# A change to a kernel

A Trainium2 kernel in raw Bass. Each change is traced through the code before it is run; then its result is given, and at the end why.

## The inputs

From the reference program:

~~~python
kernel_name = 'mk_gnn_preln_d1_gnn_r8_cac31f'
_drawn_inputs = setup_inputs
def setup_inputs(seed: int=0):
    np.random.seed(seed)
    _w = jnp.asarray
    def _rec_inputs():
        import jax
        import jax.numpy as jnp
        _gk = jax.random.key(seed)
        x = -0.0003713 + 1 * jax.random.normal(jax.random.fold_in(_gk, 1), (6250, 128), jnp.float32)
        _s = jax.random.randint(jax.random.fold_in(_gk, 2), (50000,), 0, 6250, jnp.int32)
        _d = jax.random.randint(jax.random.fold_in(_gk, 3), (50000,), 0, 6250, jnp.int32)
        _loop = jnp.arange(6250, dtype=jnp.int32)
        src = jnp.concatenate([_s, _d, _loop])
        dst = jnp.concatenate([_d, _s, _loop])
        _o = jnp.argsort(dst, stable=True)
        src = src[_o]
        dst = dst[_o]
        edge_type_8 = jax.random.randint(jax.random.fold_in(_gk, 12), (106250,), 0, 8, jnp.int32)
        return (x, src, dst, edge_type_8)
    x, src, dst, edge_type_8 = _rec_inputs()
    def _L0_gnn_setup():
        import jax, jax.numpy as jnp
        import numpy as np
        N_NODES = 12500
        N_EDGES = 75000
        DIM = 128
        NUM_RELS = 8
        key = jax.random.key(seed)
        k_x, k_ei, k_et, k_w, k_root = jax.random.split(key, 5)
        x = jax.random.normal(k_x, (N_NODES, DIM), dtype=jnp.float32)
        edge_index = jax.random.randint(k_ei, (2, N_EDGES), 0, N_NODES, dtype=jnp.int64)
        edge_type = jax.random.randint(k_et, (N_EDGES,), 0, NUM_RELS, dtype=jnp.int64)
        W = jax.random.normal(k_w, (NUM_RELS, DIM, DIM), dtype=jnp.float32) * 0.05
        W_root = jax.random.normal(k_root, (DIM, DIM), dtype=jnp.float32) * 0.05
        bias = jnp.zeros((DIM,), dtype=jnp.float32)
        return {'x': x, 'W': W, 'W_root': W_root, 'bias': bias, 'edge_index': edge_index, 'edge_type': edge_type}
    _L0_gnn_all = _L0_gnn_setup()
    _L0_gnn_in = {k: v for k, v in _L0_gnn_all.items() if k in ('W', 'W_root', 'bias')}
    del _L0_gnn_all
    return {'x': x, 'src': src, 'dst': dst, 'edge_type_8': edge_type_8, 'L0_gnn_W': _L0_gnn_in['W'], 'L0_gnn_W_root': _L0_gnn_in['W_root'], 'L0_gnn_bias': _L0_gnn_in['bias']}
def setup_inputs(seed=0):
    import zlib
    import numpy as np
    out = dict(_drawn_inputs(seed))
    spreads = {'L0_gnn_bias': (0.0, 0.1)}
    factors = {}
    for name, (base, spread) in spreads.items():
        noise = np.random.default_rng([zlib.crc32(name.encode()), seed]).standard_normal(out[name].shape)
        drawn = base * np.exp(spread * noise) if base else spread * noise
        out[name] = jnp.asarray(drawn.astype(out[name].dtype))
    for name, factor in factors.items():
        out[name] = (out[name] * factor).astype(out[name].dtype)
    return out
~~~

## The kernel

This version passes the check below. Parts that the changes do not touch are left out, as marked.

~~~python
from contextlib import ExitStack
from math import ceil, floor, sqrt
import numpy as np
import concourse.bass as bass
from concourse import mybir
P = 128
F = 128
R = 8
N = 6250
E = 106250
WHOLE = 48
SPARE = 5
RAW = P + SPARE
TILES = WHOLE + ceil((E - WHOLE * P) / RAW)
GT = 3
GROUPS = 5
IT = GT * GROUPS
BLK = 116
ITERS = ceil(TILES / IT)
BLOCKS = ceil(N / BLK)
LAG = 2
GALL = ceil(TILES / GT)
ENDG = (ITERS - 1) * GROUPS
LASTB = range(BLOCKS - LAG - 1, BLOCKS)
ENDB = LASTB[0] - 1
ENDI = ITERS - 2
EARLY = ENDI * GROUPS
LASTN = N - (BLOCKS - 1) * BLK
LC = N // P
REST = N - P * LC
REST_CUTS = (0, REST // 16 * 16, REST)
NORM_CUTS = [0, 4] + list(range(10, 47, 6)) + [LC + 1]
NORM_STEPS = len(NORM_CUTS) - 1
LOADS = 6
CH = BLOCKS // LOADS
BLK_CUTS = (0, BLK // 16 * 16, BLK)
# ... lines 37 to 39 left out
RC = 126
RG = RC // GT
CHUNKS = ceil(TILES / RC)
ROWS_L = TILES - (CHUNKS - 1) * RC
PAD_DST = N
PAD_TYPE = 31
# ... lines 46 to 51 stand in the diff
    a, b = j * NODES_PER_TILE, (j + 1) * NODES_PER_TILE
# ... lines 53 to 66 stand in the diff
STATICS = LAG + 5
ZERO_CUTS = [0, 3200, 4800, 6400, 8000, 2 * R * (SPAN + WINN)]
ZERO_STEPS = len(ZERO_CUTS) - 1
H_STORES = 16 * (NORM_STEPS + len(REST_CUTS) - 1)
NODE_BITS = 13
NOWHERE = 1023
HOLE = float(NOWHERE << NODE_BITS)
LOOPS = 16
SLOTS = 32
ABOVE = 4096.0
LOOP_FLAG = 1024.0
PARTS = ((0, 1), (1, 2), (3, 2), (5, 2))
# ... lines 79 to 83 left out
def rgcn(nc, x, src, dst, etype, w, w_root, bias, out):
    f32, bf16, i32 = mybir.dt.float32, mybir.dt.bfloat16, mybir.dt.int32
    ALU, ACT, AX = mybir.AluOpType, mybir.ActivationFunctionType, mybir.AxisListType
    table = nc.dram_tensor("h_table", [N, F], f32, kind="Internal").ap()
    sums = nc.dram_tensor("segment_sums", [TRASH + P, VW], f32, kind="Internal").ap()
    with ExitStack() as ctx:
        def sb(name, shape, dt=f32):
            return ctx.enter_context(nc.sbuf_tensor(name, shape, dt))
        def pb(name, shape, dt=f32):
            return ctx.enter_context(nc.psum_tensor(name, shape, dt))
        def sem(name):
            return ctx.enter_context(nc.semaphore(name))
        x_all = sb("x_all", [P, BLOCKS, F])
# ... lines 97 to 109 left out
        e_rows_i = sb("e_rows_i", [RC, 3, CHUNKS, RAW + 1], i32)
# ... lines 111 to 127 left out
        top = sb("top", [RC, CHUNKS, SLOTS])
        words_i = sb("words_i", [P, 2 * RC], i32)
        key_i = sb("key_i", [P, 2 * RC], i32)
        src_i = sb("src_i", [P, CHUNKS * RC], i32)
        key_f = sb("key_f", [P, CHUNKS * RC])
        loop_key = sb("loop_key", [GT * SLOTS, CHUNKS * RG])
# ... lines 134 to 143 stand in the diff
        own_part = sb("own_part", [P, R, BLK])
        cnt_row = sb("cnt_row", [1, R, BLK])
# ... lines 146 to 155 stand in the diff
        ident = sb("ident", [P, P])
        ones = sb("ones", [P, P])
        ones_bf = sb("ones_bf", [P, P], bf16)
        flags_bf = sb("flags_bf", [GT * SLOTS, P], bf16)
        iota = sb("iota", [P, WIN])
# ... lines 161 to 183 left out
        g_x = sb("g_x", [P, F])
        g_out = sb("g_out", [P, F])
# ... lines 186 to 188 left out
        g_eq = sb("g_eq", [P, P])
        g_low = sb("g_low", [P, P])
        g_before = sb("g_before", [P, P])
        g_col = sb("g_col", [P, 3])
        g_row = sb("g_row", [P, 1])
# ... lines 194 to 201 stand in the diff
        edges_in = [sem("src_in"), sem("dst_in"), sem("type_in")]
        x_in = [sem(f"x_in{c}") for c in range(NORM_STEPS)]
        pads, ident_made, iota_made, laps_made, low_made, rows_made = (
            sem("pads"), sem("ident_made"), sem("iota_made"), sem("laps_made"), sem("low_made"), sem("rows_made"))
        eps_made, ones_made, zeros_made, ring_cleared, top_made = (
            sem("eps_made"), sem("ones_made"), sem("zeros_made"), sem("ring_cleared"), sem("top_made"))
        table_loaded = sem("table_loaded")
        stats_done, aggr_done, std_ready, rstd_done, norm_ready = (
            sem("stats_done"), sem("aggr_done"), sem("std_ready"), sem("rstd_done"), sem("norm_ready"))
        h_ready, h_stored = sem("h_ready"), sem("h_stored")
        t_stats_done, t_aggr_done, t_std_ready, t_rstd_done, t_norm_ready, t_h_ready = (
            sem("t_stats_done"), sem("t_aggr_done"), sem("t_std_ready"), sem("t_rstd_done"), sem("t_norm_ready"), sem("t_h_ready"))
        h_blocks_in, x_blocks_in = sem("h_blocks_in"), sem("x_blocks_in")
        src0_f, dst_conv, type_conv, src_conv = sem("src0_f"), sem("dst_conv"), sem("type_conv"), sem("src_conv")
        src0_T, heads_ready, base_T, laps_T = sem("src0_T"), sem("heads_ready"), sem("base_T"), sem("laps_T")
        src0_i, base_ready, minus_base_ready = sem("src0_i"), sem("base_ready"), sem("minus_base_ready")
        laps_ready, at_ready, near_step = sem("laps_ready"), sem("at_ready"), sem("near_step")
        off_step, prep_step = sem("off_step"), sem("prep_step")
        word_low = sem("word_low")
        words_full, words_T, words_sb, key_i_ready, src_ready, key_ready = (
            sem("words_full"), sem("words_T"), sem("words_sb"), sem("key_i_ready"), sem("src_ready"), sem("key_ready"))
        top_full, loops_T, loop_key_ready = sem("top_full"), sem("loops_T"), sem("loop_key_ready")
        idx_ready, onehot_ready, loophot_ready = sem("idx_ready"), sem("onehot_ready"), sem("loophot_ready")
        gathered = [sem(f"gathered{j}") for j in range(2 * IT)]
        group_summed, group_added = sem("group_summed"), sem("group_added")
        passed = sem("passed")
        fold_done, summed, cnt_taken, slot_clear = sem("fold_done"), sem("summed"), sem("cnt_taken"), sem("slot_clear")
        own_h, own_T, own_sb, own_part_made, blk_made = (
# ... lines 230 to 236 stand in the diff
        g_idx_ready, g_gathered, g_keys, g_spread = sem("g_idx_ready"), sem("g_gathered"), sem("g_keys"), sem("g_spread")
        g_eq_ready, g_summed, g_put_ready, g_put_written = (
            sem("g_eq_ready"), sem("g_summed"), sem("g_put_ready"), sem("g_put_written"))
        g_in, g_sums_in, g_means, g_T = sem("g_in"), sem("g_sums_in"), sem("g_means"), sem("g_T")
        g_own, g_own_T, g_own_sb, g_means_sb, g_z, g_y, g_stored = (
            sem("g_own"), sem("g_own_T"), sem("g_own_sb"), sem("g_means_sb"), sem("g_z"), sem("g_y"), sem("g_stored"))
        block = ctx.enter_context(nc.Block())
        def static(i, value=0):
            return isinstance(i, int) and i == value
        def tiles_in(i, q):
            return GT if not isinstance(i, int) else max(0, min(GT, TILES - i * IT - q * GT))
        def block_of(i, lag):
            return i - lag if not isinstance(i, int) or 0 <= i - lag < BLOCKS else None
        def slot_at(i):
            return IT if isinstance(i, int) and i in (1, 3) else 0
        def uses_of(i):
            return (i // 2 + 1) if isinstance(i, int) and i < AHEAD - 1 else i - 1
        def from_x(i, q):
            return isinstance(i, int) and i * GROUPS + q < XG
        def part_at(i, q, step_i, step_q):
# ... lines 257 to 264 stand in the diff
            for i in range(0, STATICS):
                iteration(i)
            before_loop()
            with eng.Fori(STATICS, ENDI) as i:
                iteration(i)
            end()
# ... lines 271 to 278 stand in the diff
        badT = acc_flat[0:1, 1024:1025]
        heads_of = ident[0:RC, 0:RC].rearrange("p (g j) -> p g j", j=GT)
        @block.sync
        def _(sp):
            def rows_of(v, t, rows, chunks, w, step=RAW):
                ap = [[step, rows], [1, w]] if chunks is None else [[step, rows], [RC * step, chunks], [1, w]]
                return bass.AP(v.tensor, start_of(t), ap)
            def chunks(a, v):
                w, done = RAW + (a == 1), edges_in[a]
                sp.dma_start(e_rows_i[0:WHOLE, a, 0, 0:w], rows_of(v, 0, WHOLE, None, w, P)).then_inc(done, 16)
                sp.dma_start(e_rows_i[WHOLE:RC, a, 0, 0:w], rows_of(v, WHOLE, RC - WHOLE, None, w)).then_inc(done, 16)
                sp.dma_start(e_rows_i[:, a, 1:CHUNKS - 1, 0:w], rows_of(v, RC, RC, CHUNKS - 2, w)).then_inc(done, 16)
                sp.dma_start(e_rows_i[0:ROWS_L - 1, a, CHUNKS - 1, 0:w],
                             rows_of(v, RC * (CHUNKS - 1), ROWS_L - 1, None, w)).then_inc(done, 16)
                sp.dma_start(e_rows_i[ROWS_L - 1:ROWS_L, a, CHUNKS - 1, 0:EDGES_L],
                             rows_of(v, TILES - 1, 1, None, EDGES_L)).then_inc(done, 16)
            x_rows = x[0:P * LC, :].rearrange("(p c) f -> p c f", c=LC)
            table_rows = table[0:P * LC, :].rearrange("(p c) f -> p c f", c=LC)
            def load_x(k):
                at = slice(NORM_CUTS[k], min(NORM_CUTS[k + 1], LC))
                sp.dma_start(x_all[:, at, :], x_rows[:, at, :]).then_inc(x_in[k], 16)
                if k == NORM_STEPS - 1:
                    for a, e in zip(REST_CUTS[:-1], REST_CUTS[1:]):
                        sp.dma_start(x_all[a:e, LC, :], x[P * LC + a:P * LC + e, :]).then_inc(x_in[k], 16)
# ... lines 303 to 313 left out
            for k in range(NORM_STEPS):
                at = slice(NORM_CUTS[k], min(NORM_CUTS[k + 1], LC))
                sp.wait_ge(h_ready, NORM_CUTS[k + 1])
                sp.dma_start(table_rows[:, at, :], h_all[:, at, :]).then_inc(h_stored, 16)
# ... lines 318 to 371 left out
        def _(pool):
# ... lines 373 to 393 left out
            def first_gathers(i):
                for j in range(IT):
# ... lines 396 to 403 left out
                    slot, t = slot_at(i) + j, i * IT + j
# ... lines 405 to 444 left out
        def _(act):
# ... lines 446 to 448 left out
            def deviations(k):
                at = slice(NORM_CUTS[k], NORM_CUTS[k + 1])
                act.wait_ge(aggr_done, k + 1)
                nc.scalar.activation(std[:, at], mv[:, at, 1], ACT.Sqrt, bias=eps[:, :]).then_inc(std_ready, 1)
            def tile_deviations(q):
                at = slice(q * GT, (q + 1) * GT)
# ... lines 455 to 460 left out
            for k in range(NORM_STEPS):
# ... lines 462 to 477 left out
                for c in range(NORM_CUTS[k], NORM_CUTS[k + 1]):
                    nc.scalar.activation(h_all[:, c, :], x_all[:, c, :], ACT.Relu, bias=nmr[:, c:c + 1],
                                         scale=rstd[:, c:c + 1]).then_inc(h_ready, 1)
# ... lines 481 to 494 left out
            def tile_h(q):
                act.wait_ge(t_norm_ready, q + 1)
                for t in range(q * GT, (q + 1) * GT):
                    nc.scalar.activation(hg[:, t, :], hg[:, t, :], ACT.Relu, bias=t_nmr[:, t:t + 1],
                                         scale=t_rstd[:, t:t + 1]).then_inc(t_h_ready, 1)
# ... lines 500 to 544 left out
            def iteration(i):
                b = block_of(i, LAG)
                slot = slot_of(b) if b is not None else None
# ... lines 548 to 577 left out
            def end():
                b1, b2, b3 = LASTB
# ... lines 580 to 596 left out
            with act.If(general):
                def block_h(b, n):
# ... lines 599 to 607 left out
                    for r in range(R):
                        at = (r % (R // 2)) * BLK
# ... lines 610 to 615 left out
        def _(dve):
# ... lines 617 to 627 left out
            def moments(k):
                dve.wait_ge(x_in[k], 16 * (len(REST_CUTS) if k == NORM_STEPS - 1 else 1))
                for c in range(NORM_CUTS[k], NORM_CUTS[k + 1]):
                    last = nc.vector.bn_stats(stats[:, c, :], x_all[:, c, :])
# ... lines 632 to 635 left out
                for c in range(NORM_CUTS[k], NORM_CUTS[k + 1]):
                    last = nc.vector.bn_aggr(mv[:, c, :], stats[:, c, :])
                last.then_inc(aggr_done, 1)
            def scales(k):
                at = slice(NORM_CUTS[k], NORM_CUTS[k + 1])
# ... lines 641 to 645 left out
            def tile_moments(q):
                for t in range(q * GT, (q + 1) * GT):
                    dve.wait_ge(gathered[t], 16)
                    last = nc.vector.bn_stats(t_stats[:, t, :], hg[:, t, :])
                last.then_inc(t_stats_done, 1)
                dve.wait_ge(t_stats_done, q + 1)
                for t in range(q * GT, (q + 1) * GT):
                    last = nc.vector.bn_aggr(t_mv[:, t, :], t_stats[:, t, :])
                last.then_inc(t_aggr_done, 1)
            def tile_scales(q):
                at = slice(q * GT, (q + 1) * GT)
# ... lines 657 to 684 left out
            steps = [0]
# ... lines 686 to 717 left out
            def spare_into_hole(part, k):
# ... lines 719 to 723 left out
                last = nc.vector.tensor_tensor(words[:, 0:n, 0:P], words[:, 0:n, 0:P], fill[:, k % 2, 0:n, :], ALU.add)
# ... lines 725 to 729 left out
            def loop_tops(part):
# ... lines 731 to 738 left out
                for k in range(n):
                    last = nc.vector.max(out=top[:, c0 + k, 8:LOOPS], in_=loop_rest[:, k, :])
                last.then_inc(top_full, 1)
# ... lines 742 to 755 left out
            def loop_keys(part):
                c0, n = PARTS[part]
                dve.wait_ge(loops_T, part + 1)
                nc.vector.tensor_scalar(loop_key[:, c0 * RG:(c0 + n) * RG], loopsT[:, 0:n * RG],
                                        -1.0, ABOVE, ALU.mult, ALU.add).then_inc(loop_key_ready, 1)
# ... lines 761 to 766 left out
            def loops_differ(part):
                c0, n = PARTS[part]
                checked(nc.vector.scalar_tensor_tensor(out=unequal[:, 0:n, :], in0=e_rows[:, 0, c0:c0 + n, 0:RAW], scalar=HOLE,
                                                       in1=dst_of[:, c0:c0 + n, 0:RAW], op0=ALU.add, op1=ALU.subtract))
                checks_done()
                checked(nc.vector.tensor_tensor(unequal[:, 0:n, :], unequal[:, 0:n, :], ends[:, 0:n, :], ALU.mult))
                checks_done()
            def extremes(part):
                c0, n = PARTS[part]
# ... lines 776 to 781 stand in the diff
                    clear_ring(k)
                if k == 5:
                    group_heads()
                if k == 7:
                    group_bases()
# ... lines 787 to 805 left out
            def windows_in_ring():
                dve.wait_ge(low_made, 1)
                dve.wait_ge(base_ready, 1)
                nc.vector.tensor_tensor(dev[:, :], base[:, 0:GALL], low[:, 0:GALL], ALU.subtract).then_inc(near_step, 1)
                dve.wait_ge(near_step, 1)
                nc.vector.tensor_scalar(near[:, :], dev[:, :], 0.0, float(LIVE * BLK - WINN), ALU.max,
                                        ALU.min).then_inc(near_step, 1)
                dve.wait_ge(near_step, 2)
                nc.vector.tensor_scalar(near[:, EARLY:], near[:, EARLY:], float(BLK), None, ALU.max).then_inc(near_step, 1)
                dve.wait_ge(near_step, 3)
                nc.vector.tensor_tensor(near[:, :], near[:, :], low[:, 0:GALL], ALU.add).then_inc(near_step, 1)
                dve.wait_ge(laps_made, 1)
                dve.wait_ge(near_step, 4)
# ... lines 819 to 846 stand in the diff
                    dve.wait_ge(group_added, g)
                dve.wait_ge(group_summed, g + 1)
                nc.vector.tensor_tensor(ring[:, :, :, at], ring[:, :, :, at],
                                        acc[:, q, :, :].rearrange("p a (r n) -> p a r n", r=R),
                                        ALU.add).then_inc(group_added, 1)
            def finish_sums(b, groups):
                dve.wait_ge(group_added, groups)
                def fold():
                    k = b // RING
                    nc.vector.tensor_tensor(ring[:, :, :, 0:WINN], ring[:, :, :, 0:WINN], ring[:, :, :, SPAN:],
                                            ALU.add).then_inc(fold_done, 1)
                    dve.wait_ge(fold_done, 2 * k + 1)
                    if isinstance(b, int) and b + RING >= BLOCKS:
                        return
                    nc.vector.memset(ring[:, :, :, SPAN:], 0.0).then_inc(fold_done, 1)
                    dve.wait_ge(fold_done, 2 * k + 2)
                    settled(dve)
                if not isinstance(b, int):
                    with dve.If((b % RING) == 0):
                        fold()
                elif b % RING == 0:
                    fold()
                dve.sem_inc(summed, 1)
# ... lines 870 to 939 stand in the diff
                        tile_scales(g + 1)
                    if static(i):
                        if q == 0:
# ... lines 943 to 953 stand in the diff
                        run_ends(part_at(i, q, 0, 0))
                    if part_at(i, q, 0, 1) is not None:
                        ranks_and_words(part_at(i, q, 0, 1))
                    if part_at(i, q, 0, 2) is not None:
                        loops_differ(part_at(i, q, 0, 2))
                    if part_at(i, q, 0, 3) is not None:
                        spare_into_hole(part_at(i, q, 0, 3), 0)
                        spare_into_hole(part_at(i, q, 0, 3), 1)
                    if part_at(i, q, 0, 4) is not None:
# ... lines 963 to 978 left out
            def check_order():
                cols, c1 = [], 4 * len(PARTS)
# ... lines 981 to 1008 left out
                for values, op, limit in ((dev[:, :], ALU.max, LIVE * BLK - WINN + 0.5), (dev[:, :], ALU.min, -0.5),
                                          (dev[:, EARLY:], ALU.min, BLK - 0.5), (base[:, 0:1], ALU.max, 0.5)):
                    c = len(cols)
                    checked(nc.vector.tensor_reduce(ext[:, c:c + 1], values, AX.X, op))
                    cols.append((limit, ALU.is_gt if op == ALU.max else ALU.is_lt))
                assert len(cols) == CHECKS
                checks_done()
                for c, (limit, cmp) in enumerate(cols):
                    last = nc.vector.tensor_scalar(bad[:, c:c + 1], ext[:, c:c + 1], limit, None, cmp)
                checked(last)
                checks_done()
# ... lines 1020 to 1084 stand in the diff
            with dve.If(general):
                def chained(ins, k):
                    ins.then_inc(g_step, 1)
                    dve.wait_ge(g_step, k)
                    settled(dve)
                chained(nc.vector.memset(g_h[:, F:VW], 0.0), 1)
                chained(nc.vector.memset(g_h[:, F:F + 1], 1.0), 2)
                dve.wait_ge(g_const, 3)
                TILE_STEPS = 6
                def edge_tile(t):
# ... lines 1095 to 1108 left out
                    nc.vector.tensor_scalar(g_key[:, :], ones[:, :], key, None, ALU.mult).then_inc(g_keys, 1)
                    dve.wait_ge(g_spread, t + 1)
                    nc.vector.tensor_scalar(g_eq[:, :], fin[:, 0, 0:P], key, None, ALU.is_equal).then_inc(g_eq_ready, 1)
# ... lines 1112 to 1118 left out
                    nc.vector.scalar_tensor_tensor(out=g_put[:, :], in0=g_col[:, 1:2], scalar=g_col[:, 2:3],
                                                   in1=g_row[:, :], op0=ALU.mult, op1=ALU.add).then_inc(g_put_written, 1)
# ... lines 1121 to 1123 left out
                    nc.vector.tensor_copy(g_v[:, :], fin[:, 1, 0:VW]).then_inc(g_put_ready, 1)
# ... lines 1125 to 1128 left out
                def block_means(b, n, first_step):
# ... lines 1130 to 1134 left out
                    for r in range(R):
                        last = nc.vector.tensor_scalar(g_s[0:n, r, 0:F], g_s[0:n, r, 0:F], g_c[0:n, r:r + 1], None, ALU.mult)
# ... lines 1137 to 1139 left out
                    nc.vector.tensor_tensor(g_out[0:n, :], zp[0:n, 0:F], g_x[0:n, :], ALU.add).then_inc(g_y, 1)
# ... lines 1141 to 1145 left out
        def _(pe):
# ... lines 1147 to 1155 left out
            def word_transposes(part):
                c0, n = PARTS[part]
                pe.wait_ge(words_full, part + 1)
                for k in range(n):
                    last = nc.tensor.transpose(wordsT[:, k * RC:(k + 1) * RC], words[:, k, 0:P], ident[0:RC, 0:RC])
                last.then_inc(words_T, 1)
            def loop_transposes(part):
# ... lines 1163 to 1165 left out
                for k in range(n):
                    for j in range(GT):
                        last = nc.tensor.matmul(loopsT[j * SLOTS:(j + 1) * SLOTS, k * RG:(k + 1) * RG],
                                                top[:, c0 + k, :], heads_of[:, :, j], start=True, stop=True,
                                                tile_position=(0, j * SLOTS))
                last.then_inc(loops_T, 1)
# ... lines 1172 to 1177 left out
            def count_laps():
                pe.wait_ge(laps_ready, 1)
                nc.tensor.matmul(lapsT, ones[:, 0:1], laps[:, :], start=True, stop=True).then_inc(laps_T, 1)
            def sums_of(i, q, n):
                g = i * GROUPS + q
# ... lines 1183 to 1201 stand in the diff
                nc.tensor.matmul(acc[:, q, 1, :], flags_bf[:, :], loophot[:, q, :],
                                 start=False, stop=True, skip_group_check=True).then_inc(group_summed, 1)
# ... lines 1204 to 1210 stand in the diff
                pe.wait_ge(own_sb, b + 1)
                settled(pe)
                for r in range(R):
                    last = nc.tensor.transpose(cntT[:, r:r + 1], cnt_row[:, r, :], ident[0:1, 0:1])
                last.then_inc(cnt_T, 1)
# ... lines 1216 to 1226 stand in the diff
                                            start=True, stop=True)
                if done is not None:
                    last.then_inc(done, 1)
            def root(n, first_one):
                nc.tensor.matmul(zp[0:n, 0:F], hT[:, 0:n], wr_sb[:, :], start=first_one, stop=False)
                return nc.tensor.matmul(zp[0:n, 0:F], ones[0:1, 0:n], bias_sb[:, :], start=False, stop=True)
            def root_of(b):
                pe.wait_ge(cnt_sb, b + 1)
                root(BLK, True).then_inc(z_root, 1)
            def iteration(i):
                b, done = block_of(i, LAG), block_of(i, LAG + 1)
                for q in range(GROUPS):
# ... lines 1239 to 1247 left out
                    if static(i, 2) and q == 0:
                        pe.wait_ge(at_ready, 1)
# ... lines 1250 to 1262 left out
                    if part_at(i, q, 1, 1) is not None:
                        pe.wait_ge(group_added, i * GROUPS + q - 2)
                        word_transposes(part_at(i, q, 1, 1))
                    if part_at(i, q, 1, 3) is not None:
                        pe.wait_ge(group_added, i * GROUPS + q - 2)
# ... lines 1268 to 1270 left out
            def end():
                b1, b2, b3 = LASTB
# ... lines 1273 to 1308 left out
            with pe.If(general):
# ... lines 1310 to 1315 left out
                def block_out(b, n):
# ... lines 1317 to 1319 left out
                    for r in range(R):
                        at = (r % (R // 2)) * BLK
                        last = nc.tensor.transpose(fin[:, r // (R // 2), at:at + n], g_s[0:n, r, 0:F], ident[0:n, 0:n])
# ... lines 1323 to 1345 left out
~~~

## The check

Each version is built for the chip and then run in the instruction-level simulator with its race detector on. The run must end, and the outputs must be finite and agree with the reference within bounds. A version can fail by a data race, a semaphore race, a deadlock, NaN or inf, wrong values, a read of memory that it has not written, or a refusal by the build. The simulator fills memory that was never written with NaN and refuses most reads of bytes that still belong to an earlier tile. The race detector takes semaphore waits and drains, with what follows from them, as order. Queue order serves between TensorE's matmuls and transposes, except in the row-tile case below; on another engine it does not order a compute instruction's write after an earlier compute instruction's read, whatever the distance. It also counts as data races, when nothing orders them, two engines on one PSUM bank and 32-partition quadrant, reads included; two matmuls from different row tiles of one tiling mode into one bank and quadrant; and two Pool instructions in which different Q7 cores both read or both write the same 16 partitions, the cores being counted from each operand's start partition. A wait on an engine's compute instruction covers its earlier compute instructions. Most reads of SBUF or PSUM bytes last written under another tensor's name are refused, padding included.

## Change 1, to the kernel above

~~~diff
--- before.py
+++ after.py
@@ -46,6 +46,9 @@
 EPS = 1e-5
 NODES_PER_TILE = N * RAW / E
 FLAT = 6.0
+HOT = 24
+HOT_STEP = 4
+PLACES = 8
 def start_of(t):
     return t * P if t <= WHOLE else WHOLE * P + (t - WHOLE) * RAW
 def window(j):
@@ -53,14 +56,12 @@
     spread = lambda nodes: FLAT * sqrt(nodes * N / E)
     return max(0, floor(a - spread(a))), ceil(b + 1 + spread(b))
 EDGES_L = E - start_of(TILES - 1)
-WINDOWS = [window(j) for j in range(GT)]
-WINN = WINDOWS[-1][1]
+WINDOWS = [(max(a, j * HOT_STEP), min(b, j * HOT_STEP + HOT)) for j, (a, b) in enumerate(map(window, range(GT)))]
+WINN = (GT - 1) * HOT_STEP + HOT
 WIN = WINN * R
-OHW = max(b - a for a, b in WINDOWS) * R
 SPAN = RING * BLK
 TRASH = ceil(BLOCKS * SEG / P) * P
 INV_STEPS = 3
-ADDS = R + 1
 VW = F + 4
 XG = 8
 AHEAD = LAG + 3
@@ -134,10 +135,10 @@
         base = sb("base", [P, CHUNKS * RG])
         near = sb("near", [P, GALL])
         laps = sb("laps", [P, GALL])
-        at_i = sb("at_i", [1, GALL], i32)
+        at_i = sb("at_i", [1, ITERS, PLACES], i32)
         idx = sb("idx", [P, IT], i32)
         hg = sb("hg", [P, 2 * IT, F])
-        onehot = sb("onehot", [P, IT, OHW])
+        onehot = sb("onehot", [P, IT, R, HOT])
         loophot = sb("loophot", [GT * SLOTS, GROUPS, WIN], bf16)
         ring = sb("ring", [P, 2, R, SPAN + WINN])
         blk = sb("blk", [P, R, BLK])
@@ -146,10 +147,10 @@
         cnt = sb("cnt", [BLK, R])
         unflag = sb("unflag", [BLK, R])
         cnt1 = sb("cnt1", [BLK, R])
-        inv = sb("inv", [BLK, R])
+        inv = sb("inv", [BLK, R + 1])
         h_own = sb("h_own", [P, F])
         hT = sb("hT", [P, BLK])
-        even = sb("even", [BLK, F])
+        y_sum = sb("y_sum", [BLK, F])
         w_sb = sb("w_sb", [P, R, F])
         wr_sb = sb("wr_sb", [P, F])
         bias_sb = sb("bias_sb", [1, F])
@@ -194,8 +195,9 @@
         g_s = hg[:, :, :].rearrange("p s f -> p (s f)")[:, 0:R * VW].rearrange("p (r v) -> p r v", r=R)
         g_c = sb("g_c", [P, R])
         acc = pb("acc", [P, GROUPS, 2, 256])
-        fin = pb("fin", [P, 2, 512])
-        zp = pb("zp", [P, 512])
+        z = pb("z", [P, 3, 512])
+        fin = z[:, 0:2, :]
+        zp = z[:, 2, :]
         cntT = zp[0:BLK, P:P + R]
         ownT = zp[:, 256:256 + BLK]
         src0_in, consts_in = sem("src0_in"), sem("consts_in")
@@ -230,7 +232,7 @@
             sem("own_h"), sem("own_T"), sem("own_sb"), sem("own_part_made"), sem("blk_made"))
         cnt_T, cnt_sb, inv_step = sem("cnt_T"), sem("cnt_sb"), sem("inv_step")
         z_low, z_root, z_high = sem("z_low"), sem("z_root"), sem("z_high")
-        term_added, y_ready, stored = sem("term_added"), sem("y_ready"), sem("stored")
+        scaled, y_summed, y_ready, stored = sem("scaled"), sem("y_summed"), sem("y_ready"), sem("stored")
         check_step, bad_ready, bad_sum, flag_ready = sem("check_step"), sem("bad_ready"), sem("bad_sum"), sem("flag_ready")
         g_zeroed, g_added, g_step, g_const = sem("g_zeroed"), sem("g_added"), sem("g_step"), sem("g_const")
         g_edges, g_padded = sem("g_edges"), sem("g_padded")
@@ -257,8 +259,6 @@
             if not isinstance(i, int) or q != step_q or not (i - step_i) % 2 or not 1 <= i - step_i <= 2 * len(PARTS) - 3:
                 return None
             return (i - step_i + 1) // 2
-        def terms_before(b):
-            return (ADDS - 1) * b + (max(0, b - ENDB) if isinstance(b, int) else 0)
         def settled(eng):
             eng.sem_inc(passed, 1)
         def run_iterations(eng, iteration, end, before_loop=lambda: None):
@@ -271,8 +271,10 @@
         acc_flat = acc[:, :, :, :].rearrange("p q a w -> p (q a w)")
         leadT = acc_flat[0:RC, 1024:1024 + CHUNKS]
         baseT = acc_flat[:, 2048:2048 + CHUNKS * RG]
-        fin_flat = fin[:, :, :].rearrange("p a w -> p (a w)")
-        lapsT = fin_flat[0:1, 0:GALL]
+        z_flat = z[:, :, :].rearrange("p a w -> p (a w)")
+        lapsT = z_flat[0:1, 0:GALL]
+        products = e_rows_i[:, :, :, :].rearrange("p a c e -> p (a c e)")[0:BLK, 0:(R + 1) * F].bitcast(f32)
+        products = products.rearrange("p (r f) -> p r f", f=F)
         src0T = zp[:, 0:WHOLE]
         wordsT = acc_flat[:, 1536:1536 + 2 * RC]
         loopsT = acc_flat[0:GT * SLOTS, 0:2 * RG]
@@ -776,6 +778,7 @@
                 for k, (v, op) in enumerate(((ends, ALU.max), (ends, ALU.min), (unequal, ALU.max), (unequal, ALU.min))):
                     checked(nc.vector.tensor_reduce(ext[0:RC, 4 * part + k:4 * part + k + 1], v[:, 0:n, :], AX.XY, op))
             nc.vector.memset(top[:, :, :], 0.0).then_inc(top_made, 1)
+            nc.vector.memset(inv[:, R:R + 1], 1.0).then_inc(eps_made, 1)
             for k in range(NORM_STEPS):
                 moments(k)
                 if 1 <= k < ZERO_STEPS:
@@ -819,28 +822,31 @@
                 nc.vector.tensor_scalar(laps[:, :], near[:, :], laps_at[:, 0:1], None, ALU.is_ge).then_inc(laps_ready, 1)
             def places():
                 dve.wait_ge(laps_T, 1)
-                nc.vector.scalar_tensor_tensor(out=at_i[:, :], in0=lapsT, scalar=-float(SPAN), in1=near[0:1, :],
-                                               op0=ALU.mult, op1=ALU.add).then_inc(at_ready, 1)
+                for p0, p1 in ((2, GROUPS), (GROUPS, (ITERS - 1) * GROUPS), ((ITERS - 1) * GROUPS, GALL + 2)):
+                    rows, cols = slice(p0 // GROUPS, (p1 - 1) // GROUPS + 1), slice(p0 % GROUPS, (p1 - 1) % GROUPS + 1)
+                    span = lambda v: v.rearrange("p (i q) -> p i q", q=cols.stop - cols.start)
+                    last = nc.vector.scalar_tensor_tensor(out=at_i[:, rows, cols], in0=span(lapsT[:, p0 - 2:p1 - 2]),
+                                                          scalar=-float(SPAN), in1=span(near[0:1, p0 - 2:p1 - 2]),
+                                                          op0=ALU.mult, op1=ALU.add)
+                last.then_inc(at_ready, 1)
                 dve.wait_ge(at_ready, 1)
                 dve.wait_ge(ring_cleared, ZERO_STEPS)
-            by_node = iota[:, :].rearrange("p (r n) -> p r n", r=R)
-            def onehots(i, q, n, between):
+            nodes_by_tile = bass.AP(iota[:, :].tensor, 0, [[WIN, P], [HOT_STEP, GT], [WINN, R], [1, HOT]])
+            def places_of(i):
+                at = [dve.alloc_register(f"at{i if isinstance(i, int) else 'loop'}_{q}") for q in range(GROUPS)]
+                row = at_i[0:1, i, 0:GROUPS] if isinstance(i, int) else \
+                    at_i[0:1, bass.ds(i, 1), 0:GROUPS].rearrange("p a q -> p (a q)")
+                dve.load(at, row)
+                return [dve.snap(reg, donate=True, min_val=0, max_val=SPAN - 1) for reg in at]
+            def onehots(i, q):
                 g = i * GROUPS + q
-                if not static(i):
-                    dve.wait_ge(group_summed, g - GROUPS + 1)
-                for j in range(n):
-                    t = q * GT + j
-                    a, e = WINDOWS[j]
-                    nc.vector.tensor_scalar(onehot[:, t, 0:(e - a) * R].rearrange("p (r n) -> p r n", r=R), by_node[:, :, a:e],
-                                            key_f[:, bass.ds(i * IT + t, 1)], None,
-                                            ALU.is_equal).then_inc(onehot_ready, 1)
-                    if between:
-                        between.pop(0)()
+                nc.vector.tensor_tensor(onehot[:, q * GT:(q + 1) * GT, :, :], nodes_by_tile,
+                                        key_f[:, bass.ds(g * GT, GT)].unsqueeze(2).unsqueeze(3)
+                                        .to_broadcast([P, GT, R, HOT]), ALU.is_equal).then_inc(onehot_ready, 1)
                 nc.vector.tensor_scalar(loophot[:, q, :], iota[0:GT * SLOTS, :], loop_key[:, bass.ds(g, 1)], None,
                                         ALU.is_equal).then_inc(loophot_ready, 1)
-            def add_group(g, q, n, cleared_slots):
-                start = dve.value_load(at_i[0:1, bass.ds(g, 1)], min_val=0, max_val=SPAN - 1)
-                at = bass.ds(start, WINN)
+            def add_group(g, q, place, cleared_slots=None):
+                at = bass.ds(place, WINN)
                 if cleared_slots is not None:
                     dve.wait_ge(slot_clear, cleared_slots)
                 if not static(g):
@@ -870,70 +876,58 @@
             def make_block(b):
                 slot = bass.ds((b % RING) * BLK, BLK)
                 dve.wait_ge(own_sb, b + 1)
-                settled(dve)
                 nc.vector.scalar_tensor_tensor(out=own_part[:, :, :], in0=ring[:, 1, :, slot], scalar=LOOP_FLAG / 2,
                                                in1=hT[:, :].unsqueeze(1).to_broadcast([P, R, BLK]),
                                                op0=ALU.is_ge, op1=ALU.mult).then_inc(own_part_made, 1)
                 if not static(b):
                     dve.wait_ge(z_high, b)
-                    settled(dve)
                 dve.wait_ge(own_part_made, b + 1)
-                settled(dve)
                 nc.vector.tensor_tensor(blk[:, :, :], ring[:, 0, :, slot], own_part[:, :, :], ALU.add).then_inc(blk_made, 1)
-            def inverse_counts(b):
-                def without_flag():
-                    dve.wait_ge(cnt_sb, b + 1)
-                    nc.vector.tensor_scalar(unflag[:, :], cnt[:, :], LOOP_FLAG / 2, 1.0 - LOOP_FLAG, ALU.is_ge,
-                                            ALU.mult).then_inc(inv_step, 1)
-                def at_least_one():
-                    dve.wait_ge(inv_step, INV_STEPS * b + 1)
-                    nc.vector.scalar_tensor_tensor(out=cnt1[:, :], in0=cnt[:, :], scalar=1.0, in1=unflag[:, :],
-                                                   op0=ALU.max, op1=ALU.add).then_inc(inv_step, 1)
-                def inverse():
-                    if not static(b):
-                        dve.wait_ge(y_ready, b)
-                    dve.wait_ge(inv_step, INV_STEPS * b + 2)
-                    settled(dve)
-                    nc.vector.reciprocal(inv[:, :], cnt1[:, :]).then_inc(inv_step, 1)
-                return [without_flag, at_least_one, inverse]
-            def add_terms(b, terms):
+            def without_flag(b):
+                dve.wait_ge(cnt_sb, b + 1)
+                nc.vector.tensor_scalar(unflag[:, :], cnt[:, :], LOOP_FLAG / 2, 1.0 - LOOP_FLAG, ALU.is_ge,
+                                        ALU.mult).then_inc(inv_step, 1)
+            def at_least_one(b):
+                dve.wait_ge(inv_step, INV_STEPS * b + 1)
+                nc.vector.scalar_tensor_tensor(out=cnt1[:, :], in0=cnt[:, :], scalar=1.0, in1=unflag[:, :],
+                                               op0=ALU.max, op1=ALU.add).then_inc(inv_step, 1)
+            def inverse(b):
+                dve.wait_ge(inv_step, INV_STEPS * b + 2)
+                nc.vector.reciprocal(inv[:, 0:R], cnt1[:, :]).then_inc(inv_step, 1)
+            def scale(b, r0, r1, done):
+                zs = z_flat[0:BLK, 0:(R + 1) * F].rearrange("p (r f) -> p r f", f=F)
+                if r0 == 0:
+                    dve.wait_ge(inv_step, INV_STEPS * (b + 1))
+                if static(b) and r0 == 0:
+                    dve.wait_ge(type_conv, CHUNKS)
+                    dve.wait_ge(eps_made, 4)
+                dve.wait_ge(z_high if r1 > R else z_low, b + 1)
+                last = nc.vector.tensor_tensor(products[:, r0:r1, :], zs[:, r0:r1, :],
+                                               inv[:, r0:r1].unsqueeze(2).to_broadcast([BLK, r1 - r0, F]), ALU.mult)
+                if done is not None:
+                    last.then_inc(done, 1)
+            def sum_terms(b):
+                dve.wait_ge(scaled, b + 1)
+                nc.vector.tensor_reduce(y_sum[:, :], products.rearrange("p r f -> p f r"), AX.X, ALU.add).then_inc(y_summed, 1)
+            def add_x(b):
                 x_b = x_all[0:BLK, bass.ds(b, 1), :].rearrange("p a f -> p (a f)")
-                def term(k):
-                    def step():
-                        done = y_ready if k == ADDS - 1 else term_added
-                        if k == 0:
-                            if static(b):
-                                dve.wait_ge(x_blocks_in, 16 * (LOADS * (len(BLK_CUTS) - 1) + 1))
-                            dve.wait_ge(z_root, b + 1)
-                            nc.vector.tensor_tensor(x_b, zp[0:BLK, 0:F], x_b, ALU.add).then_inc(done, 1)
-                            return
-                        r = k - 1
-                        if r == 0:
-                            dve.wait_ge(z_low, b + 1)
-                            dve.wait_ge(inv_step, INV_STEPS * (b + 1))
-                        if r == R // 2:
-                            dve.wait_ge(z_high, b + 1)
-                        dve.wait_ge(term_added, terms_before(b) + k)
-                        at = (r % (R // 2)) * F
-                        nc.vector.scalar_tensor_tensor(out=x_b, in0=fin[0:BLK, r // (R // 2), at:at + F],
-                                                       scalar=inv[:, r:r + 1], in1=x_b,
-                                                       op0=ALU.mult, op1=ALU.add).then_inc(done, 1)
-                    return step
-                return [term(k) for k in terms]
+                if static(b):
+                    dve.wait_ge(x_blocks_in, 16 * (LOADS * (len(BLK_CUTS) - 1) + 1))
+                dve.wait_ge(y_summed, b + 1)
+                nc.vector.tensor_tensor(x_b, y_sum[:, :], x_b, ALU.add).then_inc(y_ready, 1)
             def iteration(i):
                 b, done = block_of(i, LAG), block_of(i, LAG + 1)
+                at = None if static(i) else places_of(i)
                 for q in range(GROUPS):
                     g = i * GROUPS + q
-                    between = []
+                    onehots(i, q)
                     if done is not None:
                         if q == 1:
-                            between = inverse_counts(done)
-                        if q >= 2:
-                            between = add_terms(done, range((q - 2) * 3, (q - 1) * 3))
-                    if tiles_in(i, q):
-                        onehots(i, q, tiles_in(i, q), between)
-                    for step in between:
-                        step()
+                            without_flag(done)
+                        if q == 2:
+                            scale(done, 0, R + 1, scaled)
+                        if q == 3:
+                            sum_terms(done)
                     if isinstance(g, int) and g + 2 < XG:
                         tile_moments(g + 2)
                     if isinstance(g, int) and g + 1 < XG:
@@ -943,11 +937,19 @@
                             windows_in_ring()
                         if q == 1:
                             places()
-                    if not (isinstance(g, int) and (g < 2 or g - 2 >= GALL)):
-                        at = (i - 1, q + 3) if q < 2 else (i, q - 2)
-                        add_group(g - 2, at[1], tiles_in(*at), 2 * (done + 1) if q == 2 and done is not None else None)
+                            at = places_of(i)
+                    if not isinstance(g, int) or g >= 2:
+                        add_group(g - 2, (q - 2) % GROUPS, at[q],
+                                  2 * (done + 1) if q == 2 and done is not None else None)
+                    if done is not None:
+                        if q == 1:
+                            at_least_one(done)
+                        if q == 4:
+                            add_x(done)
                     if q == 1 and b is not None:
-                        finish_sums(b, min(i * GROUPS, GALL) if isinstance(i, int) else i * GROUPS)
+                        finish_sums(b, i * GROUPS)
+                    if q == 1 and done is not None:
+                        inverse(done)
                     if q == 3 and b is not None:
                         make_block(b)
                     if part_at(i, q, 0, 0) is not None:
@@ -1020,65 +1022,58 @@
                 nc.vector.tensor_reduce(bad1[:, :], bad[:, :], AX.X, ALU.max).then_inc(bad_ready, 1)
                 dve.wait_ge(key_ready, len(PARTS))
                 dve.wait_ge(loop_key_ready, len(PARTS))
-            def in_turn(steps):
-                for step in steps:
-                    step()
-            def add_last_terms(b):
-                x_b = x_all[0:BLK, b, :]
-                dve.wait_ge(z_root, b + 1)
-                nc.vector.tensor_tensor(x_b, zp[0:BLK, 0:F], x_b, ALU.add).then_inc(term_added, 1)
-                dve.wait_ge(z_low, b + 1)
-                dve.wait_ge(inv_step, INV_STEPS * (b + 1))
-                for r in range(R):
-                    z = fin[0:BLK, r // (R // 2), (r % (R // 2)) * F:(r % (R // 2) + 1) * F]
-                    if r == R // 2:
-                        dve.wait_ge(z_high, b + 1)
-                    if r == 0:
-                        dve.wait_ge(y_ready, b)
-                        nc.vector.tensor_scalar(even[:, :], z, inv[:, r:r + 1], None, ALU.mult).then_inc(term_added, 1)
-                    else:
-                        to = x_b if r % 2 else even[:, :]
-                        dve.wait_ge(term_added, terms_before(b) + r)
-                        nc.vector.scalar_tensor_tensor(out=to, in0=z, scalar=inv[:, r:r + 1], in1=to,
-                                                       op0=ALU.mult, op1=ALU.add).then_inc(term_added, 1)
-                dve.wait_ge(term_added, terms_before(b + 1))
-                nc.vector.tensor_tensor(x_b, even[:, :], x_b, ALU.add).then_inc(y_ready, 1)
+            def inverse_counts(b):
+                without_flag(b)
+                at_least_one(b)
+                inverse(b)
+            def terms(b):
+                scale(b, 0, R + 1, scaled)
+                sum_terms(b)
+                add_x(b)
             def end():
                 b1, b2, b3 = LASTB
-                onehots(ENDI, 0, GT, [])
-                add_group(EARLY - 2, 3, GT, None)
-                onehots(ENDI, 1, GT, inverse_counts(ENDB - 1))
-                add_group(EARLY - 1, 4, GT, None)
+                at, at_last = places_of(ENDI), places_of(ITERS - 1)
+                onehots(ENDI, 0)
+                add_group(EARLY - 2, 3, at[0])
+                onehots(ENDI, 1)
+                inverse_counts(ENDB - 1)
+                add_group(EARLY - 1, 4, at[1])
                 finish_sums(ENDB, EARLY)
                 finish_sums(b1, EARLY)
-                onehots(ENDI, 2, GT, add_terms(ENDB - 1, range(0, 3)))
-                add_group(EARLY, 0, GT, 2 * ENDB)
+                onehots(ENDI, 2)
+                scale(ENDB - 1, 0, R + 1, scaled)
+                add_group(EARLY, 0, at[2], 2 * ENDB)
                 make_block(ENDB)
-                onehots(ENDI, 3, GT, add_terms(ENDB - 1, range(3, 6)))
-                add_group(EARLY + 1, 1, GT, None)
-                in_turn(add_terms(ENDB - 1, range(6, ADDS)))
-                onehots(ENDI, 4, GT, inverse_counts(ENDB))
+                onehots(ENDI, 3)
+                sum_terms(ENDB - 1)
+                add_group(EARLY + 1, 1, at[3])
+                add_x(ENDB - 1)
+                onehots(ENDI, 4)
+                inverse_counts(ENDB)
+                add_group(EARLY + 2, 2, at[4])
                 for q in range(2):
-                    onehots(ITERS - 1, q, GT, [])
-                add_last_terms(ENDB)
-                add_group(EARLY + 2, 2, GT, None)
+                    onehots(ITERS - 1, q)
+                terms(ENDB)
                 make_block(b1)
-                add_group(EARLY + 3, 3, GT, None)
-                in_turn(inverse_counts(b1))
+                add_group(EARLY + 3, 3, at_last[0])
+                inverse_counts(b1)
                 dve.wait_ge(bad_sum, 1)
                 nc.vector.tensor_scalar(flag[:, :], badT, 1.0, None, ALU.min).then_inc(flag_ready, 1)
-                add_last_terms(b1)
-                add_group(EARLY + 4, 4, GT, None)
+                add_group(EARLY + 4, 4, at_last[1])
+                terms(b1)
                 finish_sums(b2, ENDG)
                 make_block(b2)
-                in_turn(inverse_counts(b2))
-                add_group(ENDG, 0, GT, None)
-                add_last_terms(b2)
-                add_group(ENDG + 1, 1, GT, None)
+                inverse_counts(b2)
+                add_group(ENDG, 0, at_last[2])
+                terms(b2)
+                add_group(ENDG + 1, 1, at_last[3])
                 finish_sums(b3, GALL)
                 make_block(b3)
-                in_turn(inverse_counts(b3))
-                add_last_terms(b3)
+                inverse_counts(b3)
+                scale(b3, 0, R // 2, None)
+                scale(b3, R // 2, R + 1, scaled)
+                sum_terms(b3)
+                add_x(b3)
             run_iterations(dve, iteration, end, check_order)
             dve.wait_ge(flag_ready, 1)
             general = dve.value_load(flag[0:1, 0:1], min_val=0, max_val=1)
@@ -1183,19 +1178,20 @@
                 if not static(i):
                     pe.wait_ge(group_added, g - GROUPS + 1)
                 both = acc[:, q, :, :].rearrange("p a (r n) -> p a r n", r=R)
+                pe.wait_ge(onehot_ready, g + 1)
                 for j in range(n):
                     t = q * GT + j
                     a, e = WINDOWS[j]
-                    hot = onehot[:, t, 0:(e - a) * R]
-                    pe.wait_ge(onehot_ready, i * IT + t + 1)
+                    hot = slice(a - j * HOT_STEP, e - j * HOT_STEP)
                     slot = slot_at(i) + t
                     if from_x(i, q):
                         pe.wait_ge(t_h_ready, i * IT + t + 1)
                     else:
                         pe.wait_ge(gathered[slot], 16 * uses_of(i))
-                    nc.tensor.matmul(both[:, 0, :, a:e], hg[:, slot, :], hot.rearrange("p (r n) -> p r n", r=R),
+                    nc.tensor.matmul(both[:, 0, :, a:e], hg[:, slot, :], onehot[:, t, :, hot],
                                      start=(j == 0), stop=(j == n - 1), skip_group_check=True)
-                    halves = hot.bitcast(bf16).rearrange("p (r n h) -> p r n h", r=R, h=2)[:, :, :, 1]
+                    halves = onehot[:, t, :, :].rearrange("p r n -> p (r n)").bitcast(bf16)
+                    halves = halves.rearrange("p (r n h) -> p r n h", r=R, h=2)[:, :, hot, 1]
                     nc.tensor.matmul(both[:, 1, :, a:e], ones_bf[:, :], halves,
                                      start=False, stop=False, skip_group_check=True)
                 pe.wait_ge(loophot_ready, g + 1)
@@ -1204,7 +1200,7 @@
             def own_transpose(b):
                 pe.wait_ge(own_h, b + 1)
                 if not static(b):
-                    pe.wait_ge(term_added, terms_before(b - 1) + 1)
+                    pe.wait_ge(scaled, b)
                 nc.tensor.transpose(ownT, h_own[0:BLK, :], ident[0:BLK, 0:BLK]).then_inc(own_T, 1)
             def count_transposes(b):
                 pe.wait_ge(cnt_taken, b + 1)
@@ -1216,11 +1212,8 @@
             def relations(b, r0, r1, done):
                 if r0 == 0:
                     pe.wait_ge(blk_made, b + 1)
-                if not static(b) and r0 % (R // 2) == 0:
-                    if r0 == 0:
-                        pe.wait_ge(term_added, terms_before(b - 1) + R // 2 + 1)
-                    else:
-                        pe.wait_ge(y_ready, b)
+                if not static(b) and r0 == 0:
+                    pe.wait_ge(scaled, b)
                 for r in range(r0, r1):
                     at = (r % (R // 2)) * F
                     last = nc.tensor.matmul(fin[0:BLK, r // (R // 2), at:at + F], blk[:, r, :], w_sb[:, r, :],
~~~

### Trace

1. The hunks, in order.
 - Constants: HOT=24, HOT_STEP=4, PLACES=8. WINDOWS are clamped, and OHW and ADDS go.
 - SBUF: `at_i` becomes [1, ITERS, 8], `onehot` [P, IT, R, 24], `inv` gains a column, and `even` becomes `y_sum`.
 - PSUM: `fin` and `zp` become views of one three-bank tensor `z`.
 - Semaphores: `scaled` and `y_summed` replace `term_added`.
 - `products` is a view of `e_rows_i`.
 - A DVE memset of `inv[:, R:R+1]` increments `eps_made`.
 - `places`, `places_of`, `onehots` and `add_group` are rewritten.
 - The block's output becomes `scale`, `sum_terms`, `add_x`. Several waits and `settled` calls go.
 - `end` follows the new steps.
 - PE takes slices of the new `onehot` and waits on `scaled`.

2. Sizes. (106250-6144)/133 = 752.7, so TILES = 801, ITERS = 54, GALL = 267 = 801/3 and CHUNKS = 7. Every group has exactly three tiles, so dropping the tile count loses nothing. ENDI = 52, EARLY = 260, ENDG = 265.

3. Windows. The old ones are (0,13), (3,23), (9,32); the new ones are (0,13), (4,23), (9,32). WINN stays 32. The PE slices are 0:13, 0:19 and 1:24, all within 24. The one dropped node place lies about 5.6 of the spread's units below the tile's mean start, as against 6. The iota pattern reaches 2*4+7*32+23 = 255, the last of WIN = 256. Three free dims match the rank of the existing ring add, and both SBUF inputs start at partition 0.

4. `onehots` loses its wait on `group_summed`. Does group g overwrite slot q while group g-5's matmuls read it? Before `onehots(g)`, DVE has passed `add_group(g-3)`, which waited `group_summed >= g-2`. That covers g-5. In `end`, group 265 follows `add_group(262)` and reuses group 260's slot; group 266 reuses 261's. PE's `pe.wait_ge(onehot_ready, g + 1)` matches one increment per group.

5. `z` banks. `scale` reads 9*128 = 1152 floats, through banks 0 and 1 and the first 128 of bank 2. The Trainium skill says the PSUM hazard between engines is per bank and quadrant. Can PE or ACT touch bank 2 meanwhile? `own_transpose(b)` waits `scaled >= b`, and `count_transposes(b)` follows `own_sb`. `relations` waits `scaled >= b` before its low half, and its high half follows in PE order. Root's place before `z_high` is in lines left out; the removed `z_root` wait leans on it.

6. Deadlock? `scale(done)` at q=2 waits `z_high`, which the old code first needed at q=3. `onehots(i, 2)` is now issued before that wait, so PE's group (i, 2) can proceed: its `group_added >= g-4` is already met by g-2 additions. The old code needed `z_high` before its q=3 onehots were complete, so PE had to issue it before finishing group (i, 3). No cycle shows.

7. Reuse on DVE itself.
 - `products`: `add_x(b)` waits `y_summed`, so `scale(b+1)` is ordered after the reduce.
 - `y_sum`: `add_x(b)` is at q=4. The next iteration's `finish_sums` waits `group_added >= i*GROUPS`, an increment from a later DVE instruction, before `sum_terms` at q=3. In `end`, `inverse_counts` or `make_block` supplies such a wait.
 - `inv`: `inverse(b+1)` waits the second `inv_step` of its block, issued after `scale(b)`.
 - `cnt1` and `unflag` are protected by the `inv_step` waits that `inverse` and `scale` make.

8. `products` over `e_rows_i`. The row is 3*7*134 = 2814 words, and 1152 cover the sources and part of the destinations. The tensor keeps its name, so its own writes make the bytes good. `scale(0)` waits `type_conv >= CHUNKS`. Whether the source conversions come before the type ones on that engine is in lines left out. The other increments of `eps_made` are left out as well.

9. `places`, range by range.
 - (2, 5) writes `at_i[:, 0:1, 2:5]` from laps 0 to 2.
 - (5, 265) writes rows 1 to 52, columns 0 to 4: 260 values.
 - (265, 269) writes row 53, columns 0 to 3, from 263 to 266.
 - Not written: row 0 columns 0 and 1, and row 53 column 4.

 The index mapping is right: `add_group(0)` takes row 0 column 2, 263 takes row 53 column 0, and 266 takes column 3.

10. `places_of`. It reads `at_i[0:1, i, 0:GROUPS]`, all five columns. At i=0, q=1, `at = places_of(i)` loads row 0 columns 0 to 4, so `dve.load(at, row)` reads two words that no printed line writes. `places_of(ITERS - 1)` reads row 53 column 4 in the same state. Does a memset close it? The old `at_i` was fully written by one instruction, and the diff adds no memset of it. Nothing printed writes these words.

11. Are those values used? At i=0, `at[0]` and `at[1]` are skipped by `g >= 2`, and `at[4]` of the last row is never taken. So no wrong address follows. The read itself still happens, and each register goes through `dve.snap(reg, donate=True, min_val=0, max_val=SPAN - 1)`. Never-written bytes carry a NaN pattern, which as int32 is outside 0..SPAN-1. The check names reads of unwritten memory as a failure. How strictly a register load is tested is not shown; the Trainium skill does not say.

12. Remaining legality. The strided `tensor_reduce` has in [116, 128, 9], out [116, 128]. `scale` has one PSUM input and one broadcast SBUF input. SBUF grows by about 480+660 bytes. Register use is five per unrolled iteration with donation; the limit is not shown.

13. Weighing. The rewritten ordering closes on printed waits, apart from the hidden orders in steps 5 and 8. The unwritten `at_i` words loaded in iteration 0 are certain on every schedule and are met before any block output. The forecast is a refusal for reading memory never written, tempered by the loaded values being unused.

Verdict before the run: it reads memory that it has not written, or goes out of bounds (chance of passing: 42 in 100).

### Result

The version read memory that it had not written, or went out of bounds.

~~~text
RuntimeError: Attempt to read data for sbuf tensor at_i (id: 47) accessed memory that's partially uninitialized
~~~

## Trying a fix

Steps 9 and 10 found it: `at_i`, the tensor in the message, is loaded by `places_of` while row 0 columns 0 and 1 are unwritten; row 53 column 4 is the same slip. The repair tried here writes those three words before `at_ready`. The id 47 is only a tensor label.

~~~diff
--- before.py
+++ after.py
@@ -823,4 +823,6 @@
             def places():
                 dve.wait_ge(laps_T, 1)
+                nc.vector.memset(at_i[:, 0, 0:2], 0)
+                nc.vector.memset(at_i[:, ITERS - 1, GROUPS - 1:GROUPS], 0)
                 for p0, p1 in ((2, GROUPS), (GROUPS, (ITERS - 1) * GROUPS), ((ITERS - 1) * GROUPS, GALL + 2)):
                     rows, cols = slice(p0 // GROUPS, (p1 - 1) // GROUPS + 1), slice(p0 % GROUPS, (p1 - 1) % GROUPS + 1)
~~~

The two memsets fill exactly the three missing words with 0, inside 0..SPAN-1. They overlap no other write, and the existing wait on `at_ready` covers them because they precede the incrementing instruction. No space or semaphore is added. The failure came early, so later faults may still show: the reuse of `e_rows_i` by `products` and the dropped `z_root` wait both rest on left-out lines. Passing is more likely than not. Chance of passing: 75 in 100.

The patched version passed the check.

The run confirms the memsets for the simulator; the patched version was not run on a chip. They add two DVE instructions and give up no part of the change. They make the loaded words written, which satisfies the check, but every register that the kernel uses holds the same value as without them; the loads in `places_of` could be narrowed instead. "Exactly the three missing words" holds only for columns 0 to 4: columns 5 to 7 stay unwritten, and no printed line reads them. Neither memset was tested alone.

## Why change 1 failed

The deciding rule is the check's: no register load of SBUF words that the version has not written, and a load of several words counts as a read of all of them even if one of its registers is never used. Before the change, one instruction wrote all of the [1, GALL] `at_i`, and each group loaded one word of it.

On a chip (not run) the stray words would reach registers that no instruction uses: `g >= 2` skips `at[0]` and `at[1]`, and `at_last[4]` is never taken. The code so points to an objection of the checker only; whether `snap` tests its bounds at run time is not shown.

The trace in hindsight. The forecast was right. Step 10 decided it, from step 9's ranges.

Step 9's list is short: "Not written: row 0 columns 0 and 1, and row 53 column 4" omits columns 5 to 7 of all 54 rows, 162 words. No printed line reads those, so the finding stands.

Step 11 left open how strictly a register load is tested. The message settles that for unwritten memory, since the read was refused although the values go unused. The step's remark that a NaN pattern lies outside the `snap` bounds was not needed for the result.

Steps 5 and 8 rested on left-out lines. The patched version leaves those orders unchanged and passed, which settles them for the simulator only.

To carry over. When per-item loads become one load of a padded row, list which columns of each row are written, the first and last rows above all, and compare them with the columns loaded.
